# A change to a kernel

A Trainium2 kernel in raw Bass. Each change is traced through the code before it is run; then its result is given, and at the end why.

## The inputs

From the reference program:

~~~python
kernel_name = 'mk_decoder_preln_d4_seqx_r8_5f64c3'
~~~

The reference program's inputs, by name, type and shape:

~~~text
x: float32 [4, 512, 128]
ctx_1024: float32 [4, 77, 128]
mask_BxS2_bk1: bool [4, 77]
L0_attn_W_qkv: float32 [128, 2048]
L0_attn_W_z: float32 [128, 1024]
L0_attn_W_b: float32 [128, 16]
L0_attn_W_a: float32 [128, 16]
L0_attn_dt_bias: float32 [16]
L0_attn_A_log: float32 [16]
L0_attn_conv_w: float32 [2048, 4]
L0_attn_norm_w: float32 [64]
L0_attn_W_out: float32 [1024, 128]
L0_xattn_Wq: float32 [128, 128]
L0_xattn_bq: float32 [128]
L0_xattn_Wk: float32 [128, 128]
L0_xattn_bk: float32 [128]
L0_xattn_Wv: float32 [128, 128]
L0_xattn_bv: float32 [128]
L0_xattn_Wo: float32 [128, 128]
L0_xattn_bo: float32 [128]
L0_ffn_gate_w: float32 [16, 128]
L0_ffn_gate_bias: float32 [16]
L0_ffn_w1: float32 [16, 64, 128]
L0_ffn_w2: float32 [16, 128, 64]
L0_ffn_w3: float32 [16, 64, 128]
L0_ffn_ws1: float32 [64, 128]
L0_ffn_ws2: float32 [128, 64]
L0_ffn_ws3: float32 [64, 128]
L1_attn_c_attn_w: float32 [384, 128]
L1_attn_c_attn_b: float32 [384]
L1_attn_q2l_w: float32 [32, 8]
L1_attn_q2l_b: float32 [32]
L1_attn_kv2l_w: float32 [32, 8]
L1_attn_kv2l_b: float32 [32]
L1_attn_l2o_w: float32 [8, 32]
L1_attn_l2o_b: float32 [8]
L1_attn_wqk_w: float32 [32, 32]
L1_attn_wqk_b: float32 [32]
L1_attn_cproj_w: float32 [128, 128]
L1_attn_cproj_b: float32 [128]
L1_xattn_Wq: float32 [128, 128]
L1_xattn_bq: float32 [128]
L1_xattn_Wk: float32 [128, 128]
L1_xattn_bk: float32 [128]
L1_xattn_Wv: float32 [128, 128]
L1_xattn_bv: float32 [128]
L1_xattn_Wo: float32 [128, 128]
L1_xattn_bo: float32 [128]
L1_ffn_router_DE: float32 [128, 8]
L1_ffn_w1_eDF: float32 [8, 128, 352]
L1_ffn_w3_eDF: float32 [8, 128, 352]
L1_ffn_w2_eFD: float32 [8, 352, 128]
L1_ffn_ws1_DF: float32 [128, 352]
L1_ffn_ws3_DF: float32 [128, 352]
L1_ffn_ws2_FD: float32 [352, 128]
L2_attn_Wk: float32 [128, 128]
L2_attn_Wq: float32 [128, 128]
L2_attn_Wv: float32 [128, 128]
L2_attn_Wo: float32 [128, 128]
L2_attn_bo: float32 [128]
L2_attn_kln_g: float32 [8]
L2_attn_kln_b: float32 [8]
L2_attn_qln_g: float32 [8]
L2_attn_qln_b: float32 [8]
L2_xattn_Wq: float32 [128, 1024]
L2_xattn_Wkv: float32 [128, 2048]
L2_xattn_Wo: float32 [1024, 128]
L2_xattn_bo: float32 [128]
L2_ffn_Wq: float32 [128, 512]
L2_ffn_Wk: float32 [128, 512]
L2_ffn_Wv: float32 [128, 512]
L2_ffn_Wqa: float32 [128, 64]
L2_ffn_Wqb: float32 [64, 512]
L2_ffn_Wka: float32 [128, 64]
L2_ffn_Wkb: float32 [64, 512]
L2_ffn_Wg1a: float32 [128, 16]
L2_ffn_Wg1b: float32 [16, 512]
L2_ffn_bg1: float32 [512]
L2_ffn_Wg2a: float32 [128, 16]
L2_ffn_Wg2b: float32 [16, 512]
L2_ffn_bg2: float32 [512]
L2_ffn_We: float32 [128, 4]
L2_ffn_Wga: float32 [128, 64]
L2_ffn_Wgb: float32 [64, 512]
L2_ffn_norm_w: float32 [64]
L2_ffn_Wo: float32 [512, 128]
L3_attn_W_in: float32 [512, 128]
L3_attn_conv_w: float32 [256, 1, 4]
L3_attn_conv_b: float32 [256]
L3_attn_W_ssm: float32 [258, 256]
L3_attn_A_log: float32 [2]
L3_attn_D_skip: float32 [2]
L3_attn_dt_bias: float32 [2]
L3_attn_W_out: float32 [128, 256]
L3_xattn_weight: float32 [128, 128]
L3_xattn_kp_w: float32 [128, 128]
L3_xattn_kp_b: float32 [128]
L3_ffn_ln_w: float32 [128]
L3_ffn_ln_b: float32 [128]
L3_ffn_router_w: float32 [128, 8]
L3_ffn_gate_w: float32 [8, 128, 256]
L3_ffn_up_w: float32 [8, 128, 256]
L3_ffn_down_w: float32 [8, 256, 128]
L3_ffn_sh_gate: float32 [128, 256]
L3_ffn_sh_up: float32 [128, 256]
L3_ffn_sh_down: float32 [256, 128]
~~~

## The kernel

This version passes the check below. Parts that the changes do not touch are left out, as marked.

~~~python
from contextlib import ExitStack
import numpy as np
import concourse.bass as bass
from concourse import mybir
F32 = mybir.dt.float32
I32 = mybir.dt.int32
BF16 = mybir.dt.bfloat16
U8 = mybir.dt.uint8
ALU = mybir.AluOpType
ACT = mybir.ActivationFunctionType
AX = mybir.AxisListType.X
P = 128
B, T, D = 4, 512, 128
NT = T // P
S2 = 77
OUT = 7
STAGES = list(range(12))
class Core:
# ... lines 19 to 32 left out
        self.psum = ctx.enter_context(nc.psum_tensor("psum", [P, 8, 512], F32))
    def sb(self, name, shape, dt=F32):
        return self.ctx.enter_context(self.nc.sbuf_tensor(name, shape, dt))
    def pass_sem(self, name):
        s = self.ctx.enter_context(self.nc.semaphore(name))
        self.pass_sems.append(s.num)
        return s
    def sem(self, name):
        s = self.half.enter_context(self.nc.semaphore(name))
        self.half_sems.append(s.num)
# ... lines 43 to 54 left out
    def bank(self, n):
        return self.psum[:, n, :]
    def warm(self, pe, count, bank=OUT):
        for _ in range(count):
            pe.matmul(self.bank(bank), self.ident_bf[:, :], self.ident_bf[:, :].unsqueeze(1).to_broadcast([P, NT, P]),
                      start=True, stop=True)
    def project(self, pe, features, weight, first=True, last=True):
        for t in range(NT):
            ins = pe.matmul(self.psum[:, OUT, t * P:(t + 1) * P], features[:, t * P:(t + 1) * P], weight,
                            start=first and t == 0, stop=last, skip_group_check=True)
        return ins
class Chain:
    def __init__(self, engine, sem, count=0):
        self.engine, self.sem, self.count = engine, sem, count
# ... lines 69 to 72 left out
def newton_rsqrt(dve, chain, v, y, t):
    chain.link(dve.tensor_scalar(y.bitcast(I32), v.bitcast(I32), 1, None, ALU.arith_shift_right))
    chain.link(dve.tensor_scalar(y.bitcast(I32), y.bitcast(I32), -1, 0x5F3759DF, ALU.mult, ALU.add))
    for last in (False, False, True):
        chain.link(dve.scalar_tensor_tensor(out=t, in0=y, scalar=-0.5, in1=y, op0=ALU.mult, op1=ALU.mult))
        chain.link(dve.tensor_tensor(t, t, v, ALU.mult))
        chain.link(dve.scalar_tensor_tensor(out=t if last else y, in0=t, scalar=0.5 if last else 1.5, in1=y,
                                            op0=ALU.add, op1=ALU.mult))
    chain.link(dve.tensor_tensor(y, y, t, ALU.add))
class Norm:
# ... lines 83 to 106 left out
    def block(self, add, bias=None, keep=False, norm=True, turn=True, scale=None, shift=None, src=None, eps=1e-5):
        m, nc, u, h, k = self.m, self.m.nc, self.uses, self.turns, self.keeps
        src = m.x if src is None else src
        with nc.Block(no_gpsimd_drain=True) as block:
            @block.scalar
            def _(act):
                for half in range(2 if turn else 0):
                    act.wait_ge(self.xn_turned, 2 * h + half + 1)
                    act.activation(m.xnT[:, half * 2 * P:(half + 1) * 2 * P], m.psum[:, half, 0:2 * P], ACT.Identity,
                                   scale=1.0 if scale is None else scale,
                                   bias=0.0 if shift is None else shift)
            @block.tensor
            def _(pe):
                if norm:
                    m.warm(pe, 9, 2)
                    pe.wait_ge(self.chain, self.links + bool(add) + 9)
                    m.warm(pe, 6, 2)
                for half in range(2 if turn else 0):
                    for t in range(2):
                        pe.wait_ge(self.xn_ready, NT * u + 2 * half + t + 1)
                        ins = pe.transpose(m.psum[:, half, t * P:(t + 1) * P], m.xn[:, 2 * half + t, :], m.ident)
# ... lines 128 to 154 left out
        self.turns += bool(turn)
        self.keeps += bool(keep)
        self.biases += bias is not None
def rank_experts(dve, chain, score, cmp, cmp2, lower, rank, E):
# ... lines 159 to 161 left out
    chain.link(dve.tensor_tensor(cmp, of_j, of_e, ALU.is_ge))
# ... lines 163 to 166 left out
def experts_stage(m, name, w, E, inter, route, weigh_output):
# ... lines 168 to 176 left out
    first = {g: min(n for n, t in enumerate(tiles) if t[0] == g) for g in range(groups)}
    last = {g: max(n for n, t in enumerate(tiles) if t[0] == g) for g in range(groups)}
    N = len(tiles)
    with ExitStack() as ctx:
# ... lines 181 to 202 left out
        with nc.Block(no_gpsimd_drain=True) as block:
            @block.tensor
            def _(pe):
# ... lines 206 to 209 left out
                def spread(g):
                    if g == 0:
                        if weigh_output:
                            m.warm(pe, 18, 4)
                        pe.wait_ge(gate_ready, 1)
                        for t in range(NT):
                            ins = pe.transpose(m.psum[0:E, 6, t * P:(t + 1) * P], gate[:, t, :], m.ident)
                        ins.then_inc(gate_turned, 1)
                        pe.wait_ge(gateT_ready, 1)
                    if g >= 2:
                        if weigh_output:
                            pe.wait_ge(hidden_ready, first[g - 2] + 1)
# ... lines 222 to 240 left out
                for n in range(N + 1):
                    if n < N:
# ... lines 243 to 246 left out
                        elif n == first[0]:
                            spread(0)
                            spread(1)
                        elif g is not None and n == first[g] and g + 1 < groups:
# ... lines 251 to 255 left out
            def _(act):
# ... lines 257 to 265 left out
                for n in range(N):
                    if n == first[0]:
                        act.wait_ge(gate_turned, 1)
                        act.activation(gateT[:, :], m.psum[0:E, 6, :], ACT.Copy).then_inc(gateT_ready, 1)
                    silu_of(n)
            @block.vector
            def _(dve):
# ... lines 273 to 276 left out
                def weigh_input(g):
                    dve.wait_ge(spread_ready, g + 1)
                    if g >= 2:
                        dve.wait_ge(up_ready, last[g - 2] + 1)
                    dve.tensor_tensor(gated[:, g % 2, :], m.xnT[:, :], m.bank(4 + g % 2),
                                      ALU.mult).then_inc(gated_ready, 1)
                for n in range(N):
                    g, _, r = tiles[n]
                    if not weigh_output:
                        if n == first[0]:
                            weigh_input(0)
                            weigh_input(1)
                        elif g is not None and n == first[g] and g + 1 < groups:
# ... lines 290 to 302 left out
def route_grouped(m, lower16, lower4, bias):
    E, G = 16, 4
    def route(dve, chain, logits, work, cmp, gate, gate_ready):
# ... lines 306 to 308 left out
        chain.link(dve.tensor_reduce(group[:, :, 0:G], biased.rearrange("p t (g e) -> p t g e", g=G), AX, ALU.max))
        rank_experts(dve, chain, group[:, :, 0:G], cmp[:, 0, :, 0:G, 0:G], cmp[:, 1, :, 0:G, 0:G],
                     lower4, rank[:, :, 0:G], G)
        chain.link(dve.tensor_scalar(keep[:, :, 0:G], rank[:, :, 0:G], 2.0, None, ALU.is_lt))
        kept = keep[:, :, 0:G].unsqueeze(3).to_broadcast([P, NT, G, E // G])
        grouped = lambda a: a.rearrange("p t (g e) -> p t g e", g=G)
        chain.link(dve.tensor_tensor(grouped(biased), grouped(biased), kept, ALU.mult))
        chain.link(dve.tensor_scalar(group[:, :, 0:G], keep[:, :, 0:G], 1e30, -1e30, ALU.mult, ALU.add))
        chain.link(dve.tensor_tensor(grouped(biased), grouped(biased),
                                     group[:, :, 0:G].unsqueeze(3).to_broadcast([P, NT, G, E // G]), ALU.add))
# ... lines 319 to 322 left out
def route_top1(m, lower):
    E = 8
# ... lines 325 to 331 left out
H = 16
HD = D // H
def cross_attention_stage(m, name, w):
    nc = m.nc
    cut = [(0, 6), (6, 12), (12, 16)]
    with ExitStack() as ctx:
# ... lines 338 to 343 left out
        prob = sb("prob", [P, NT, H, S2])
# ... lines 345 to 347 left out
        mixed = sb("mixed", [P, T])
# ... lines 349 to 352 left out
        scores_ready = sem("scores")
# ... lines 354 to 360 left out
        mixed_ready = sem("mixed")
        chain_sem = sem("chain")
        with nc.Block(no_gpsimd_drain=True) as block:
            @block.tensor
            def _(pe):
# ... lines 366 to 371 left out
                for t in range(NT):
                    base = 3 * (t % 2)
                    if t >= 2:
                        pe.wait_ge(shifted, t - 1)
                    for n, (a, b) in enumerate(cut):
                        ins = pe.matmul(m.psum[:, base + n, 0:(b - a) * S2], qT[:, t * P:(t + 1) * P],
                                        k_heads[:, a:b, :].rearrange("p h s -> p (h s)"),
                                        start=True, stop=True)
                    ins.then_inc(scores_ready, 1)
                for t in range(NT):
                    pe.wait_ge(exps_ready, t + 1)
                    m.warm(pe, 6)
                    pe.wait_ge(probs_ready, t + 1)
                    m.warm(pe, 4)
                for h in range(H + 2):
                    if h < H:
                        if h >= 2:
                            pe.wait_ge(copied_dve if h % 2 == 0 else copied_act, h // 2)
                        for t in range(NT):
                            ins = pe.transpose(m.psum[0:S2, h % 2, t * P:(t + 1) * P],
                                               prob[:, t, h, :], m.ident)
# ... lines 393 to 399 left out
                pe.wait_ge(mixed_ready, 1)
                m.project(pe, mixed[:, :], w["wo"])
            @block.scalar
            def _(act):
# ... lines 404 to 406 left out
                for t in range(NT):
                    act.wait_ge(shifted, t + 1)
                    act.activation(prob[:, t, :, :], prob[:, t, :, :], ACT.Exp,
                                   scale=float(HD) ** -0.5).then_inc(exps_ready, 1)
                for h in range(1, H, 2):
# ... lines 412 to 414 left out
                    act.activation(turned[:, h % 3, :], m.psum[0:S2, h % 2, :], ACT.Copy).then_inc(copied_act, 1)
                act.wait_ge(mixed_psum, H)
                act.activation(mixed[:, :], m.bank(6), ACT.Copy).then_inc(mixed_ready, 1)
            @block.vector
            def _(dve):
                chain = Chain(dve, chain_sem)
                def normalise_tile(dve, chain, t):
                    dve.wait_ge(exps_ready, t + 1)
                    chain.link(dve.tensor_reduce(total[:, t, :], prob[:, t, :, :], AX, ALU.add))
                    chain.link(dve.reciprocal(total[:, t, :], total[:, t, :]))
                    dve.tensor_tensor(prob[:, t, :, :], prob[:, t, :, :],
# ... lines 426 to 433 left out
                        v[:, r:H:4, 8 * r:8 * r + 8],
                        m.psum[0:S2, 2, 0:D].rearrange("p (q r d) -> p q r d", r=4, d=HD)[:, :, r, :],
                        w["bv"].rearrange("p (q r d) -> p q r d", r=4, d=HD)[:, :, r, :], ALU.add)
                ins.then_inc(k_heads_ready, 1)
                for t in range(NT):
                    dve.wait_ge(scores_ready, t + 1)
                    base = 3 * (t % 2)
                    part = lambda n: m.psum[:, base + n, 0:(cut[n][1] - cut[n][0]) * S2].rearrange(
                        "p (h s) -> p h s", s=S2)
                    for n, (a, b) in enumerate(cut):
                        ins = dve.tensor_reduce(peak[:, t, a:b], part(n), AX, ALU.max)
                    chain.link(ins)
                    for n, (a, b) in enumerate(cut):
                        ins = dve.tensor_tensor(prob[:, t, a:b, :], part(n),
                                                peak[:, t, a:b].unsqueeze(2).to_broadcast([P, b - a, S2]),
                                                ALU.subtract)
                    ins.then_inc(shifted, 1)
                    if t >= 1:
                        normalise_tile(dve, chain, t - 1)
                normalise_tile(dve, chain, NT - 1)
                for h in range(0, H, 2):
                    dve.wait_ge(head_turned, h + 1)
                    if h >= 3:
                        dve.wait_ge(mixed_psum, h - 2)
                    dve.tensor_copy(turned[:, h % 3, :], m.psum[0:S2, h % 2, :]).then_inc(copied_dve, 1)
def stage_l0_xattn(m):
    cross_attention_stage(m, "l0_xattn", m.weights("l0_xattn"))
def stage_l1_xattn(m):
    cross_attention_stage(m, "l1_xattn", m.weights("l1_xattn"))
def causal_attention(m, name, q_of, k_of, head_of, v, ones_of, shared, mixed):
    nc = m.nc
    G, R, W, SLOTS = 4, 4, 32, 3
# ... lines 466 to 476 stand in the diff
        peak = sb("peak", [P, G, NT, R])
        coarse = sb("coarse", [P, 2, NT, R], BF16)
        shift = sb("shift", [P, 2, NT, R, W])
        shiftT = sb("shiftT", [P, G, T], BF16)
        prob = sb("prob", [P, SLOTS, R, T])
        inverse = sb("inverse", [P, T])
        one_bf = sb("one_bf", [P, P], BF16)
        cleared = sem("cleared")
        scores_ready = sem("scores")
        peak_ready = sem("peak")
        coarse_ready = sem("coarse")
        shift_ready = sem("shift")
        shift_psum = sem("shift_psum")
        shiftT_ready = sem("shiftT")
        shifted_psum = sem("shifted")
        exps_ready = sem("exps")
        causal = sem("causal")
# ... lines 494 to 514 stand in the diff
                                      k_of(g)[quad(r), 0:(i + 1) * P], start=True, stop=False)
                        for r in range(R):
                            ins = pe.matmul(m.psum[:, base + r, i * P:(i + 1) * P], m.ident_bf[:, :], m.later_bf[:, :],
# ... lines 518 to 560 stand in the diff
            def _(act):
                for n, (kind, g, i) in enumerate(steps):
# ... lines 563 to 594 stand in the diff
                        dve.tensor_copy(coarse[:, g % 2, :, :], peak[:, g, :, :]).then_inc(coarse_ready, 1)
                        dve.wait_ge(coarse_ready, g + 1)
                        if g == 0:
                            dve.wait_ge(cleared, 1)
# ... lines 599 to 612 stand in the diff
    with ExitStack() as ctx:
        sb = lambda n, shape, dt=F32: ctx.enter_context(nc.sbuf_tensor(f"{name}_{n}", shape, dt))
        sem = lambda n: m.sem(f"{name}_{n}")
        q = sb("q", [P, G, T])
        k = sb("k", [P, G, T])
        v = sb("v", [P, NT, H, 32])
        mixed = sb("mixed", [P, G, T])
        pre = ExitStack()
        psb = lambda n, shape, dt=F32: pre.enter_context(nc.sbuf_tensor(f"{name}_{n}", shape, dt))
        qkv = psb("qkv", [P, 3, T])
        latent = psb("latent", [P, 2, T])
        turned = psb("rotated", [P, 2, T])
        qkv_psum = sem("qkv_psum")
        qkv_ready = sem("qkv_ready")
        lat_psum = sem("lat_psum")
        lat_ready = sem("lat_ready")
        rot_psum = sem("rot_psum")
        rot_ready = sem("rot_ready")
        wqk_psum = sem("wqk_psum")
        wqk_read = sem("wqk_read")
        v_psum = sem("v_psum")
        v_read = sem("v_read")
        chain_sem = sem("pre_chain")
        with nc.Block(no_gpsimd_drain=True) as block:
            @block.tensor
            def _(pe):
                for n in range(3):
                    pe.matmul(m.bank(n), w["qkv"][:, n, :], m.xnT[:, :], start=True,
                              stop=True).then_inc(qkv_psum, 1)
                for n in range(2 * G + 2):
                    if n < 2 * G:
                        pe.wait_ge(qkv_ready, n // G + 1)
                        if n >= 2:
                            pe.wait_ge(lat_ready, n - 1)
                        pe.matmul(m.bank(3 + n % 2), w["q2l" if n < G else "kv2l"][:, n % G, :],
                                  qkv[:, n // G, :], start=True, stop=True).then_inc(lat_psum, 1)
                    if 1 <= n <= 2 * G:
# ... lines 650 to 654 left out
                    if 2 <= n < G + 2:
# ... lines 656 to 668 left out
            def _(act):
# ... lines 670 to 673 left out
                for n in range(2 * G):
# ... lines 675 to 677 left out
                    act.activation(latent[:, n % 2, :], m.bank(3 + n % 2), ACT.Identity,
                                   bias=w["q2l_b" if n < G else "kv2l_b"]).then_inc(lat_ready, 1)
            @block.vector
            def _(dve):
                chain = Chain(dve, chain_sem)
                for n in range(2 * G + 1):
                    if n < 2 * G:
                        dve.wait_ge(lat_ready, n + 1)
                        dve.wait_ge(rot_psum, n + 1)
                        if 2 <= n < G:
                            dve.wait_ge(wqk_psum, n - 1)
                        out = turned[:, n % 2, :] if n < G else k[:, n - G, :]
                        chain.link(dve.tensor_tensor(out, m.bank(5), m.const["sin"], ALU.mult))
                        if n >= G:
                            tmp = mixed[:, n - G, :]
# ... lines 693 to 696 left out
                    if 1 <= n <= G:
# ... lines 698 to 707 left out
        causal_attention(m, name, lambda g: q[:, g, :], lambda g: k[:, g, :], lambda g, r: 4 * g + r, v,
                         lambda g: m.const["ones"][:, 0:32], False, mixed)
        y_psum = sem("y_psum")
        y_ready = sem("y_ready")
        with nc.Block(no_gpsimd_drain=True) as block:
            @block.tensor
            def _(pe):
                for g in range(G):
                    ins = pe.matmul(m.bank(6), w["l2o"][:, g, :], mixed[:, g, :], start=g == 0, stop=g == G - 1)
# ... lines 717 to 723 left out
def stage_l2_attn(m):
    nc, w, name = m.nc, m.weights("l2_attn"), "l2_attn"
    with ExitStack() as ctx:
# ... lines 727 to 731 left out
        mixed = sb("mixed", [P, 1, T])
# ... lines 733 to 746 left out
        with nc.Block(no_gpsimd_drain=True) as block:
            @block.tensor
            def _(pe):
# ... lines 750 to 754 left out
                for link in (4, 6, 11):
                    pe.wait_ge(chain_sem, link)
                    m.warm(pe, 7, 5)
                pe.wait_ge(chain_sem, 17)
                m.warm(pe, 4, 5)
                pe.wait_ge(c_ready, 1)
                for n in range(2):
                    for t in range(NT):
                        ins = pe.transpose(m.psum[:, 3 + n, t * P:(t + 1) * P], c[:, n, t, :], m.ident)
# ... lines 764 to 773 left out
            def _(dve):
                chain = Chain(dve, chain_sem)
                chain.link(dve.memset(v[:, :, :, :], 0.0))
                for n, column in enumerate((w["k_g"], w["k_b"])):
# ... lines 778 to 805 left out
        causal_attention(m, name, lambda g: q[:, :], lambda g: k[:, g, :], lambda g, r: 4 * r + g, v,
                         lambda g: w["ones_of"][:, g, :], True, mixed)
        with nc.Block(no_gpsimd_drain=True) as block:
            @block.tensor
            def _(pe):
                m.project(pe, mixed[:, 0, :], w["wo"])
def stage_l2_xattn(m):
    nc, w, name = m.nc, m.weights("l2_xattn"), "l2_xattn"
    W, J = 64, 8
    limit = 5.0 * W ** 0.5
    with ExitStack() as ctx:
# ... lines 817 to 822 left out
        prob = sb("prob", [S2, 3, T])
        rec = sb("reciprocal", [P, 2, T])
        mixed = sb("mixed", [P, 2, T])
# ... lines 826 to 831 left out
        prob_ready = sem("prob")
        pair_psum = sem("pair")
        mixed_ready = sem("mixed")
        out_done = sem("out")
        chain_sem = sem("chain")
        with nc.Block(no_gpsimd_drain=True) as block:
            @block.tensor
            def _(pe):
# ... lines 840 to 856 left out
                def mix(h):
                    j, half = divmod(h, 2)
                    pe.wait_ge(prob_ready, h + 1)
                    if half == 0 and j >= 2:
                        pe.wait_ge(mixed_ready, j - 1)
                    a = 2 * (j % 2)
                    pe.matmul(m.bank(a), v[:, j, half, :], prob[:, h % 3, :], start=half == 0, stop=half == 1)
                    pe.matmul(m.bank(a + 1), m.const["halves"][0:S2, half, :], prob[:, h % 3, :],
                              start=half == 0, stop=half == 1).then_inc(pair_psum, 1)
                def project(j):
                    pe.wait_ge(mixed_ready, j + 1)
                    m.project(pe, mixed[:, j % 2, :], w["wo"][:, j, :], j == 0, j == J - 1).then_inc(out_done, 1)
# ... lines 869 to 880 left out
            def _(act):
                def query(j):
# ... lines 883 to 885 left out
                    act.activation(q[:, j % 2, :], m.bank(4), ACT.Copy).then_inc(q_ready, 1)
                query(0)
                for h in range(H):
# ... lines 889 to 893 left out
                    act.activation(prob[:, h % 3, :], clipped[:, h % 2, :], ACT.Exp,
                                   scale=W ** -0.5).then_inc(prob_ready, 1)
            @block.vector
            def _(dve):
                chain = Chain(dve, chain_sem)
                def quotient(dve, chain, j):
                    a = 2 * (j % 2)
                    dve.wait_ge(pair_psum, 2 * j + 2)
                    chain.link(dve.reciprocal(rec[:, j % 2, :], m.bank(a + 1)))
                    if j >= 2:
                        dve.wait_ge(out_done, j - 1)
                    dve.tensor_tensor(mixed[:, j % 2, :], m.bank(a), rec[:, j % 2, :],
                                      ALU.mult).then_inc(mixed_ready, 1)
                chain.link(dve.memset(v[:, :, :, :], 0.0))
                dve.wait_ge(kv_psum, 1)
                for half in range(2):
                    rows = m.const["halves_rows"][:, half:half + 1]
                    for n, (a, b) in enumerate(((0, 6), (6, 8))):
# ... lines 912 to 939 left out
def stage_l3_attn(m):
    nc, w, name = m.nc, m.weights("l3_attn"), "l3_attn"
    NH, NS = 2, 64
    with ExitStack() as ctx:
# ... lines 944 to 976 left out
        mixed = sem("mixed")
        y_ready = sem("y")
        chain_sem, act_chain = sem("chain"), sem("act_chain")
        last = lambda i: T - i * P
        with nc.Block(no_gpsimd_drain=True) as block:
            @block.tensor
            def _(pe):
# ... lines 984 to 986 left out
                m.warm(pe, 14)
                pe.wait_ge(xs_ready, NH)
                for n, cols in ((4, w["w_b"]), (5, w["w_c"])):
                    for c in range(NH):
                        pe.matmul(m.bank(n), cols[:, c, :], xs[:, c, :], start=c == 0, stop=c == NH - 1)
# ... lines 992 to 996 left out
                for c in range(NH):
                    for t in range(NT):
                        ins = pe.transpose(m.psum[:, c, t * P:(t + 1) * P], xs[:, c, t * P:(t + 1) * P], m.ident)
                    ins.then_inc(x_turned, 1)
                m.warm(pe, 10)
                pe.wait_ge(dt_logged, 1)
                m.warm(pe, 12)
# ... lines 1004 to 1006 left out
                for n in range(2 * NT + 1):
                    if n < 2 * NT:
                        h, i = divmod(n, NT)
# ... lines 1010 to 1012 left out
                        for k in range(i, NT):
                            pe.matmul(m.psum[:, bank, (k - i) * P:last(i)],
                                      m.const["after"] if k == i else m.const["ones"],
                                      a_from[:, h, k, 0:last(k)], start=k == i, stop=k == NT - 1)
                        rows = slice(NS * h, NS * h + NS)
                        pe.matmul(m.psum[:, bank + 1, 0:last(i)], bT[rows, i * P:(i + 1) * P],
                                  cT[rows, i * P:T], start=True, stop=True).then_inc(sums_psum, 1)
                    if n >= 1:
                        h, i = divmod(n - 1, NT)
                        pe.wait_ge(mix_ready, n)
                        pe.matmul(m.psum[:, 4 + h, i * P:T], xd[:, i, h, :], mix[:, (n - 1) % 2, 0:last(i)],
                                  start=i == 0, stop=i == NT - 1).then_inc(mixed, 1)
# ... lines 1025 to 1028 left out
            def _(act):
                chain = Chain(act, act_chain)
                for c in range(NH):
                    act.wait_ge(in_psum, c + 1)
                    act.activation(xpad[:, c, 3:3 + T], m.bank(c), ACT.Copy).then_inc(x_ready, 1)
# ... lines 1034 to 1041 left out
                act.activation(bT[:, :], m.bank(4), ACT.Copy)
                act.activation(cT[:, :], m.bank(5), ACT.Copy).then_inc(bc_ready, 1)
# ... lines 1044 to 1046 left out
                for n in range(2 * NT):
# ... lines 1048 to 1050 left out
                    act.activation(decay[:, n % 2, 0:last(n % NT)], m.psum[:, 2 * (n % 2), 0:last(n % NT)],
                                   ACT.Exp).then_inc(decay_ready, 1)
            @block.vector
            def _(dve):
# ... lines 1055 to 1067 left out
                for h in range(NH):
                    for k in range(NT):
                        ins = dve.tensor_scalar(a_from[:, h, k, 0:last(k)], m.const["upto"][:, 0:last(k)],
# ... lines 1071 to 1078 left out
                def output(h):
                    dve.wait_ge(mixed, NT * (h + 1))
# ... lines 1081 to 1085 left out
                for n in range(2 * NT):
                    i = n % NT
                    d = decay[:, n % 2, 0:last(i)]
# ... lines 1089 to 1091 left out
                    if n >= 2:
                        dve.wait_ge(mixed, n - 1)
                    dve.tensor_tensor(mix[:, n % 2, 0:last(i)], d, m.psum[:, 2 * (n % 2) + 1, 0:last(i)],
# ... lines 1095 to 1099 left out
def stage_l3_xattn(m):
    nc, w, name = m.nc, m.weights("l3_xattn"), "l3_xattn"
    with ExitStack() as ctx:
# ... lines 1103 to 1113 left out
        with nc.Block(no_gpsimd_drain=True) as block:
            @block.tensor
            def _(pe):
                pe.wait_ge(taps_ready, 1)
                for n, key in enumerate(("kernel_re", "kernel_re2", "kernel_im")):
# ... lines 1119 to 1128 left out
                for n in range(2):
                    for f in range(2):
                        m.project(pe, w["inverse"][:, 2 * n + f, :], prod[:, n, f, :], n + f == 0, n + f == 2)
            @block.scalar
            def _(act):
                act.wait_ge(wave_psum, 1)
                act.activation(kernel_f[:, 0:2, :, :],
                               m.bank(0).rearrange("p (a f d) -> p a f d", a=2, d=D), ACT.Copy)
                act.activation(kernel_f[:, 2, :, :],
                               m.psum[:, 1, 0:2 * D].rearrange("p (f d) -> p f d", d=D),
                               ACT.Copy).then_inc(kernel_ready, 1)
# ... lines 1140 to 1153 left out
def stage_l2_ffn(m):
    nc, w, name = m.nc, m.weights("l2_ffn"), "l2_ffn"
    NV, E, F, W, KD = 5, 4, 4, 64, 512
    HH = 2 * F
    with ExitStack() as ctx:
# ... lines 1159 to 1166 left out
        msb = lambda n, shape, dt=F32: mid.enter_context(nc.sbuf_tensor(f"{name}_{n}", shape, dt))
# ... lines 1168 to 1196 left out
        with nc.Block(no_gpsimd_drain=True) as block:
# ... lines 1198 to 1206 left out
            def _(act):
                act.wait_ge(low_psum, 1)
                act.activation(low_a[:, :], m.bank(0), ACT.Copy)
# ... lines 1210 to 1213 left out
            def _(dve):
# ... lines 1215 to 1224 left out
                chain.link(dve.reciprocal(top[:, :], top[:, :]))
# ... lines 1226 to 1253 left out
        DVE_READS = [j for j, u in enumerate(UNITS) if u in ("g1", "g2", "k2", "share")]
        ACT_READS = [j for j in range(NU) if j not in DVE_READS]
        def read(n):
            t, j = divmod(n, NU)
            reads, s = (DVE_READS, by_dve) if j in DVE_READS else (ACT_READS, by_act)
            return s, t * len(reads) + reads.index(j) + 1
        head = lambda h: slice(W * (h % 2), W * (h % 2) + W)
        tok = lambda t: slice(t * P, (t + 1) * P)
        with nc.Block(no_gpsimd_drain=True) as block:
            @block.tensor
            def _(pe):
# ... lines 1265 to 1277 left out
                def k2_turn(bank):
                    for f in range(F):
                        ins = pe.transpose(bank[:, tok(f)], k2[:, tok(f)], m.ident)
                    return ins
                for t in range(NT):
# ... lines 1283 to 1288 left out
                    m.warm(pe, 10)
# ... lines 1290 to 1322 left out
                    def output(f):
# ... lines 1324 to 1333 left out
                        for half in range(2):
                            h = 2 * f + half
                            ins = pe.matmul(m.psum[head(half), OUT, 0:P], v[:, W * h:W * h + W], att[:, h, :],
                                            start=t == 0, stop=True, skip_group_check=True)
# ... lines 1338 to 1350 left out
                    for f in range(F if t < NT - 1 else 0):
# ... lines 1352 to 1359 left out
                        first = 3 + 2 * (f % 2)
                        for n in range(NV):
                            dst = m.psum[:, first, tok(n)] if n < 4 else m.psum[:, first + 1, 0:P]
# ... lines 1363 to 1365 left out
            def _(pool):
                pool.memset(state[:, :, :, :], 0.0)
                for t in range(NT):
# ... lines 1369 to 1372 left out
                    pool.tensor_tensor(diag[:, :, :], over(m.ident), of(share), ALU.mult)
# ... lines 1374 to 1376 left out
                    pool.tensor_tensor(after_e[:, :, :], over(m.const["after"]), of(own),
                                       ALU.mult).then_inc(masks_ready, 1)
# ... lines 1379 to 1395 left out
            def _(act):
                chain = Chain(act, act_chain)
                def take(t, j, out, func=ACT.Copy, scale=1.0):
# ... lines 1399 to 1401 left out
                def copy_out(t, f):
                    act.wait_ge(o_psum, F * t + f + 1)
                    act.activation(outT[:, f, tok(t)], m.psum[:, OUT, 0:P], ACT.Copy).then_inc(o_read, 1)
                for t in range(NT):
# ... lines 1406 to 1423 left out
                    def exponentials(f):
# ... lines 1425 to 1430 left out
                        for sign, out, done in ((-1.0 / 16, kg, kg_ready), (1.0 / 16, qg, None)):
# ... lines 1432 to 1434 left out
                            if done is not None:
                                ins.then_inc(done, 1)
# ... lines 1437 to 1450 left out
            def _(dve):
                chain = Chain(dve, main_chain)
                for t in range(NT):
# ... lines 1454 to 1472 left out
                    chain.link(dve.reciprocal(k2_sum[:, :], k2_sum[:, :]))
# ... lines 1474 to 1515 left out
                    for f in range(F if t < NT - 1 else 0):
# ... lines 1517 to 1520 left out
                        first = 3 + 2 * (f % 2)
                        for half in range(2):
                            rows, cols = head(half), slice(W * half, W * half + W)
                            new = m.psum[rows, first, :].rearrange("p (e s) -> p e s", s=P)[:, :, cols]
                            last = m.psum[rows, first + 1, cols]
                            if t == 0:
                                dve.tensor_copy(state[rows, f, 0:4, cols], new)
                                ins = dve.tensor_copy(state[rows, f, 4, cols], last)
                            else:
                                dve.tensor_tensor(state[rows, f, 0:4, cols], state[rows, f, 0:4, cols], new, ALU.add)
                                ins = dve.tensor_tensor(state[rows, f, 4, cols], state[rows, f, 4, cols], last, ALU.add)
# ... lines 1532 to 1590 left out
def stage_l0_attn(m):
    nc, w, name = m.nc, m.weights("l0_attn"), "l0_attn"
    HV, W, F, L = 16, 64, 4, 6
# ... lines 1594 to 1597 left out
    with ExitStack() as ctx:
# ... lines 1599 to 1602 left out
        msb = lambda n, shape, dt=F32: mid.enter_context(nc.sbuf_tensor(f"{name}_{n}", shape, dt))
# ... lines 1604 to 1647 left out
        tok = lambda t: slice(t * P, (t + 1) * P)
        with nc.Block(no_gpsimd_drain=True) as block:
            @block.tensor
            def _(pe):
# ... lines 1652 to 1664 left out
                def turn_v(i):
# ... lines 1666 to 1668 left out
                    for t in range(NT):
                        ins = pe.transpose(m.psum[:, 2 + i % 2, tok(t)], vT[:, i % 2, tok(t)], m.ident)
                    ins.then_inc(v_turned, 1)
                def spread(i):
                    if i == 0:
                        pe.wait_ge(rs_ready, 1)
                        for t in range(NT):
                            ins = pe.transpose(m.psum[0:HV, 6, tok(t)], rs[:, t, :], m.ident)
# ... lines 1677 to 1711 left out
            def _(act):
# ... lines 1713 to 1719 left out
                for n in range(C + 4):
                    if n < C:
# ... lines 1722 to 1724 left out
                        act.activation(xpad[:, n % 2, 3:3 + T], m.bank(n % 2), ACT.Copy).then_inc(x_ready, 1)
# ... lines 1726 to 1732 left out
                    if n == NEWTON + 1:
                        act.wait_ge(rs_turned, 1)
                        act.activation(rsT[:, :], m.psum[0:HV, 6, :], ACT.Copy).then_inc(rsT_ready, 1)
                    if n >= 11 and n - 11 < 8:
                        i = n - 11
                        act.wait_ge(v_turned, i + 1)
                        act.activation(v[:, :, i * P:(i + 1) * P], by_tile(m.bank(2 + i % 2)),
                                       ACT.Copy).then_inc(v_copied, 1)
                act.activation(a_exp[:, :], w["a_log"], ACT.Exp)
                act.activation(g_log[:, :, :], g_log[:, :, :], ACT.Ln).then_inc(logged, 1)
                for f in range(F):
                    act.wait_ge(k_turned, f + 1)
                    act.activation(k[:, :, tok(f)], by_tile(m.bank(2 + f % 2)), ACT.Copy).then_inc(k_copied, 1)
# ... lines 1746 to 1810 left out
        part = msb("part", [P, 2, 4, 2, W])
# ... lines 1812 to 1830 left out
        part_ready = sem("part")
# ... lines 1832 to 1864 left out
        with nc.Block(no_gpsimd_drain=True) as block:
            @block.tensor
            def _(pe):
# ... lines 1868 to 1879 left out
                def turn(n, pairs):
                    for p in pairs:
                        pe.wait_ge(part0_ready, unit(n, p) + 1)
                        for i in range(2):
                            for b in BLOCKS:
                                ins = pe.matmul(m.psum[b, 4 + p % 2, W * i:W * i + W], part0[b, p % 2, i, :],
                                                w["ident_blocks"][b, :], start=True, stop=True)
                        ins.then_inc(a_turned, 1)
# ... lines 1888 to 2012 left out
            def _(act):
# ... lines 2014 to 2041 left out
                def corrected(n, pairs):
                    for p in pairs:
# ... lines 2044 to 2048 left out
                        act.activation(u_[:, p, :, :], m.psum[:, 6 + half, 256:384].rearrange("p (i v) -> p i v", i=2),
                                       ACT.Copy).then_inc(u_ready, 1)
# ... lines 2051 to 2061 left out
                def half_level(n, l):
                    b = LOW if l == L else slice(0, P)
                    for p in range(4):
# ... lines 2065 to 2067 left out
                        act.activation(ax[b, p, :, :], m.psum[b, p, 0:P].rearrange("p (i t) -> p i t", i=2),
                                       ACT.Copy).then_inc(ax_ready, 1)
# ... lines 2070 to 2138 left out
            def _(dve):
# ... lines 2140 to 2161 left out
                def turn(n, pairs):
                    one = w["ident_blocks"].unsqueeze(1).to_broadcast([P, 2, W])
                    for p in pairs:
                        u = unit(n, p)
                        dve.wait_ge(part0_ready, u + 1)
                        if n >= 2:
                            dve.wait_ge(xx_psum, at(n - 2, L, p))
                        dve.tensor_tensor(xx[:, n % 2, p, XT, :, :], one, part0[:, p % 2, :, :], ALU.subtract)
                        dve.wait_ge(a_turned, u + 1)
                        dve.tensor_tensor(xx[:, n % 2, p, X, :, :], one, heads(m.psum[:, 4 + p % 2, 0:P]),
                                          ALU.subtract).then_inc(x0_ready, 1)
# ... lines 2173 to 2235 left out
                for n in range(STEPS + 1):
                    last = n >= 1
# ... lines 2238 to 2343 left out
def program(nc, x_in, context, context_mask, x_out, packed, places):
    with ExitStack() as ctx:
# ... lines 2346 to 2368 left out
        m.ident = m.const["ident"]
# ... lines 2370 to 2394 left out
        with nc.Fori(0, B) as b:
# ... lines 2396 to 2398 left out
            with nc.Block(no_gpsimd_drain=True) as block:
# ... lines 2400 to 2409 left out
                def _(pe):
                    pe.wait_ge(ctx_loaded, 32)
                    pe.transpose(m.psum[:, 0, 0:S2], ctx_rows[:, :], m.ident[0:S2, 0:S2]).then_inc(ctx_turned, 1)
# ... lines 2413 to 2475 left out
def constants():
# ... lines 2477 to 2497 left out
    inverse = np.concatenate([back_re, back_im]).reshape(4, P, T).transpose(1, 0, 2)
# ... lines 2499 to 2504 left out
    parts = [("centred", (i[:, None] <= i[None, :]) - in_half[:, None]),
# ... lines 2506 to 2513 left out
def tiles_of(a, rows=P):
    n = -(-a.shape[0] // rows)
    out = np.zeros((P, n, a.shape[1]), np.float32)
    for t in range(n):
        part = a[t * rows:(t + 1) * rows]
# ... lines 2519 to 2642 left out
    for n, parts in lay_out(i).items():
# ... lines 2644 to 2652 left out
~~~

## The check

Each version is built for the chip and then run in the instruction-level simulator with its race detector on. The run must end, and the outputs must be finite and agree with the reference within bounds. A version can fail by a data race, a semaphore race, a deadlock, NaN or inf, wrong values, a read of memory that it has not written, or a refusal by the build. The simulator fills memory that was never written with NaN and refuses most reads of bytes that still belong to an earlier tile. The race detector takes semaphore waits and drains, with what follows from them, as order. Queue order serves between TensorE's matmuls and transposes, except in the row-tile case below; on another engine it does not order a compute instruction's write after an earlier compute instruction's read, whatever the distance. It also counts as data races, when nothing orders them, two engines on one PSUM bank and 32-partition quadrant, reads included; two matmuls from different row tiles of one tiling mode into one bank and quadrant; and two Pool instructions in which different Q7 cores both read or both write the same 16 partitions, the cores being counted from each operand's start partition. A wait on an engine's compute instruction covers its earlier compute instructions. Most reads of SBUF or PSUM bytes last written under another tensor's name are refused, padding included.

## Change 1, to the kernel above

~~~diff
--- before.py
+++ after.py
@@ -466,11 +466,14 @@
     quad = lambda r: slice(W * r, W * r + W)
     steps = []
     for g in range(G):
-        for i in range(NT):
+        for i in reversed(range(NT)):
             steps.append(("scores", g, i))
-            if g > 0 and i == 1:
+            if g > 0 and i == 2:
                 steps.append(("turn", g - 1, 0))
-    steps.append(("turn", G - 1, 0))
+    parts = [[(0, 0)], [(1, 0), (3, 3 * P)], [(2, 0)]]
+    units = [(g, part) for g in range(G) for part in parts]
+    diagonals = [sum(len(part) for _, part in units[0:u + 1]) for u in range(len(units))]
+    whole = [(0, 0, 1), (1, 1, 2), (2, 2, 3), (2, 3, 4)]
     with ExitStack() as ctx:
         sb = lambda n, shape, dt=F32: ctx.enter_context(nc.sbuf_tensor(f"{name}_{n}", shape, dt))
         sem = lambda n: m.sem(f"{name}_{n}")
@@ -494,21 +497,31 @@
         group_mixed = sem("group_mixed")
         inverse_ready = sem("inverse")
         mixed_ready = sem("mixed")
-        U = G * NT
+        U = len(units)
         mix_bank = lambda g: 4 if shared else 4 + 2 * (g % 2)
         def wait_consumed(pe, n):
             kind, g, i = steps[n]
             if kind == "scores":
-                pe.wait_ge(peak_ready, NT * g + i + 1)
+                pe.wait_ge(peak_ready, NT * g + NT - i)
             else:
                 pe.wait_ge(shiftT_ready, g + 1)
+        def used(part):
+            return max(c + T - j * P for j, c in part)
         with nc.Block(no_gpsimd_drain=True) as block:
             @block.tensor
             def _(pe):
+                def turn(g, bank):
+                    pe.wait_ge(shift_ready, g + 1)
+                    for t in range(NT):
+                        ins = pe.transpose(m.psum[:, bank, t * P:(t + 1) * P],
+                                           shift[:, g % 2, t, :, :].rearrange("p r w -> p (r w)"), m.ident)
+                    ins.then_inc(shift_psum, 1)
+                m.warm(pe, 8, 0)
                 for n, (kind, g, i) in enumerate(steps):
                     base = 4 * (n % 2)
                     if n >= 2:
                         wait_consumed(pe, n - 2)
+                        m.warm(pe, 3 if i == NT - 1 else 1, base)
                     if kind == "scores":
                         for r in range(R):
                             pe.matmul(m.psum[:, base + r, 0:(i + 1) * P], q_of(g)[quad(r), i * P:(i + 1) * P],
@@ -518,43 +531,44 @@
                                             start=False, stop=True)
                         ins.then_inc(scores_ready, 1)
                     else:
-                        pe.wait_ge(shift_ready, g + 1)
-                        for t in range(NT):
-                            ins = pe.transpose(m.psum[:, base, t * P:(t + 1) * P],
-                                               shift[:, g % 2, t, :, :].rearrange("p r w -> p (r w)"), m.ident)
-                        ins.then_inc(shift_psum, 1)
+                        turn(g, base)
                 def shifted(u):
-                    g, j = divmod(u, NT)
+                    g, part = units[u]
                     if u == 0:
-                        for n in (len(steps) - 2, len(steps) - 1):
-                            wait_consumed(pe, n)
+                        wait_consumed(pe, len(steps) - 1)
+                        m.warm(pe, 3, 0)
                         pe.wait_ge(cleared, 2)
                     else:
                         pe.wait_ge(exps_ready, u)
-                    for r in range(R):
-                        pe.matmul(m.psum[:, r, 0:T - j * P], k_of(g)[quad(r), j * P:(j + 1) * P],
-                                  q_of(g)[quad(r), j * P:T], start=True, stop=False)
-                    for r in range(R):
-                        ins = pe.matmul(m.psum[:, r, 0:T - j * P], one_bf[W * r:W * r + 2, :],
-                                        shiftT[W * r:W * r + 2, g, j * P:T], start=False, stop=True)
+                    for j, c in part:
+                        for r in range(R):
+                            pe.matmul(m.psum[:, r, c:c + T - j * P], k_of(g)[quad(r), j * P:(j + 1) * P],
+                                      q_of(g)[quad(r), j * P:T], start=True, stop=False)
+                        for r in range(R):
+                            ins = pe.matmul(m.psum[:, r, c:c + T - j * P], one_bf[W * r:W * r + 2, :],
+                                            shiftT[W * r:W * r + 2, g, j * P:T], start=False, stop=True)
                     ins.then_inc(shifted_psum, 1)
                 def mix(u):
-                    g, j = divmod(u, NT)
-                    pe.wait_ge(causal, u + 1)
-                    if not shared and j == 0 and g >= 2:
-                        pe.wait_ge(mixed_ready, g - 1)
-                    first = u == 0 if shared else j == 0
-                    last = u == U - 1 if shared else j == NT - 1
-                    for n in range(2):
-                        for r in range(R):
-                            lhsT = v[:, j, head_of(g, r), :] if n == 0 else ones_of(g)
-                            ins = pe.matmul(m.psum[quad(r), mix_bank(g) + n, j * P:T], lhsT,
-                                            prob[:, u % SLOTS, r, 0:T - j * P], start=first, stop=last,
-                                            skip_group_check=True)
+                    g, part = units[u]
+                    pe.wait_ge(causal, diagonals[u])
+                    if u == 0:
+                        pe.wait_ge(shiftT_ready, G)
+                    if not shared and u % len(parts) == 0 and g >= 2:
+                        pe.wait_ge(mixed_ready, NT * (g - 1))
+                    for j, c in part:
+                        for n in range(2):
+                            for r in range(R):
+                                lhsT = v[:, j, head_of(g, r), :] if n == 0 else ones_of(g)
+                                ins = pe.matmul(m.psum[quad(r), mix_bank(g) + n, j * P:T], lhsT,
+                                                prob[:, u % SLOTS, r, c:c + T - j * P],
+                                                start=j == 0 and (g == 0 or not shared), stop=True, skip_group_check=True)
                     ins.then_inc(group_mixed, 1)
                 for u in range(U + 2):
                     if u < U:
                         shifted(u)
+                    if u == 0:
+                        wait_consumed(pe, len(steps) - 2)
+                        turn(G - 1, 4)
                     if u >= 2:
                         mix(u - 2)
             @block.scalar
@@ -563,32 +577,35 @@
                     if kind == "turn":
                         act.wait_ge(shift_psum, g + 1)
                         act.activation(shiftT[:, g, :], m.bank(4 * (n % 2)), ACT.Copy).then_inc(shiftT_ready, 1)
-                for u in range(U):
-                    j = u % NT
+                for u, (g, part) in enumerate(units):
                     act.wait_ge(shifted_psum, u + 1)
                     if u >= SLOTS:
                         act.wait_ge(group_mixed, u - SLOTS + 1)
-                    act.activation(prob[:, u % SLOTS, :, 0:T - j * P], m.psum[:, 0:R, 0:T - j * P],
+                    act.activation(prob[:, u % SLOTS, :, 0:used(part)], m.psum[:, 0:R, 0:used(part)],
                                    ACT.Exp).then_inc(exps_ready, 1)
+                    if u == 0:
+                        act.wait_ge(shift_psum, G)
+                        act.activation(shiftT[:, G - 1, :], m.bank(4), ACT.Copy).then_inc(shiftT_ready, 1)
             @block.gpsimd
             def _(pool):
                 pool.memset(shift[:, :, :, :, :], 0.0).then_inc(cleared, 1)
                 pool.memset(one_bf[:, :], 1.0).then_inc(cleared, 1)
-                for u in range(U):
+                for u, (g, part) in enumerate(units):
                     pool.wait_ge(exps_ready, u + 1)
-                    block_ = prob[:, u % SLOTS, :, 0:P]
-                    pool.affine_select(out=block_, in_=block_, pattern=[[0, R], [1, P]], compare_op=ALU.is_ge,
-                                       fill=0.0, base=0, channel_multiplier=-1).then_inc(causal, 1)
+                    for j, c in part:
+                        block_ = prob[:, u % SLOTS, :, c:c + P]
+                        pool.affine_select(out=block_, in_=block_, pattern=[[0, R], [1, P]], compare_op=ALU.is_ge,
+                                           fill=0.0, base=0, channel_multiplier=-1).then_inc(causal, 1)
             @block.vector
             def _(dve):
                 for n, (kind, g, i) in enumerate(steps):
                     if kind != "scores":
                         continue
                     base = 4 * (n % 2)
-                    dve.wait_ge(scores_ready, NT * g + i + 1)
+                    dve.wait_ge(scores_ready, NT * g + NT - i)
                     dve.tensor_reduce(peak[:, g, i, :], m.psum[:, base:base + R, 0:(i + 1) * P], AX, ALU.max,
                                       negate=True).then_inc(peak_ready, 1)
-                    if i == NT - 1:
+                    if i == 0:
                         dve.wait_ge(peak_ready, NT * (g + 1))
                         if g >= 2:
                             dve.wait_ge(shift_psum, g - 1)
@@ -599,14 +616,18 @@
                         dve.tensor_copy(shift[:, g % 2, :, :, 0], coarse[:, g % 2, :, :])
                         dve.tensor_tensor(shift[:, g % 2, :, :, 1], peak[:, g, :, :], coarse[:, g % 2, :, :],
                                           ALU.subtract).then_inc(shift_ready, 1)
+                done = 0
                 for g in range(G - 1 if shared else 0, G):
-                    dve.wait_ge(group_mixed, NT * (g + 1))
-                    if g >= 1 and not shared:
-                        dve.wait_ge(mixed_ready, g)
-                    dve.reciprocal(inverse[:, :], m.bank(mix_bank(g) + 1)).then_inc(inverse_ready, 1)
-                    dve.wait_ge(inverse_ready, 1 if shared else g + 1)
-                    dve.tensor_tensor(mixed[:, 0 if shared else g, :], m.bank(mix_bank(g)), inverse[:, :],
-                                      ALU.mult).then_inc(mixed_ready, 1)
+                    for n, first, last in whole:
+                        cols = slice(first * P, last * P)
+                        done += 1
+                        dve.wait_ge(group_mixed, len(parts) * g + n + 1)
+                        if done > NT:
+                            dve.wait_ge(mixed_ready, done - NT)
+                        dve.reciprocal(inverse[:, cols], m.psum[:, mix_bank(g) + 1, cols]).then_inc(inverse_ready, 1)
+                        dve.wait_ge(inverse_ready, done)
+                        dve.tensor_tensor(mixed[:, 0 if shared else g, cols], m.psum[:, mix_bank(g), cols],
+                                          inverse[:, cols], ALU.mult).then_inc(mixed_ready, 1)
 def stage_l1_attn(m):
     nc, w = m.nc, m.weights("l1_attn")
     G, name = 4, "l1_attn"
~~~

### Trace

1. The diff, hunk by hunk.
- Steps: `reversed(range(NT))`, a turn after `i == 2`, no last turn in `steps`. New `parts`, `units`, `diagonals`, `whole`.
- PE front: `U = len(units)`, `wait_consumed` counts `NT * g + NT - i`, `used`, a helper `turn`, and `m.warm` on bank 0 and on `base`.
- PE back: `shifted` and `mix` per unit (banks 0-3, the mix banks, `prob` slots), the last turn into bank 4, and new waits on `causal`, `shiftT_ready` and `mixed_ready`.
- ACT: exps per unit over `used(part)`, and the last `shiftT` copy from bank 4.
- Pool: one `affine_select` per (j, c).
- DVE: reversed counts, and quotients per column block from `whole`.

2. Steps by hand. g0 gives n=0..3 (i=3,2,1,0). g1 gives 4 (i=3), 5 (i=2), 6 turn 0, 7 (i=1), 8 (i=0). Turn 1 is n=11, turn 2 is n=16, and the last step is n=18 (g3, i=0). Do the counts match? DVE skips turns and increments `peak_ready` in this order, so i=3 is increment 4g+1 and i=0 is 4g+4, which is what `NT * g + NT - i` says. `scores_ready` uses the same formula, and PE issues in the same order. The counts hold.

3. Can the shift loop deadlock? At n=6 PE waits `shift_ready` >= 1, which DVE raises after n=3. For g=2 DVE waits `shift_psum` >= 1, raised at n=6; for g=3 it waits 2, raised at n=11, before g3's first step at n=14. ACT reads `m.bank(4 * (n % 2))`, the same bank as `base` at 6, 11 and 16. No cycle forms.

4. Do the warm matmuls hit a bank being read? At n they write bank `base`, which step n-2 used, after `wait_consumed(pe, n - 2)`. For n=8 that is `shiftT_ready` >= 1, so ACT has left bank 0. The opening `m.warm(pe, 8, 0)` stands just before step 0, which writes bank 0 with no wait either, at the head of the block. Each warm closes with `stop=True`, and the scores start again with `start=True`. Nothing here races on the printed lines.

5. `shifted(0)`: `wait_consumed(pe, len(steps) - 1)` waits `peak_ready` >= 16, so banks 0-3 are read out; n=18 had waited for turn 2's copy. `shiftT` for g=0 is complete at count 1, and 3 was already seen. `one_bf` is covered by `cleared` >= 2.

6. Unit 1 puts j=1 at columns 0:384 and j=3 at 384:512 of bank r. Does j=3's `start=True` spoil j=1? The Trainium skill's PSUM page says that a first matmul clears the bank's written bits and not its data. The j=1 pair, including the `one_bf` addition, was issued earlier and is not accumulated into again. Bank r always gets row tile r. `used` gives 512, 512 and 256, and all those columns are written before the Exp.

7. Last turn into bank 4: `wait_consumed(pe, len(steps) - 2)` waits `peak_ready` >= 15, covering n=17 on banks 4-7. ACT copies bank 4 after the first Exp, and `mix(0)`, the first writer of that bank afterwards, waits `shiftT_ready` >= 4. Unit 9, the first reader of `shiftT[:, 3]`, is issued after `mix(0)`. PE raises `shifted_psum` before the turn, so ACT gets there.

8. `prob` slots: the Exp of unit u >= 3 waits `group_mixed` >= u-2, i.e. `mix(u-3)`. That mix waited `diagonals[u-3]`, with values 1, 3, 4, 5, 7, 8, ..., equal to Pool's increments through that unit. The masks fall on c:c+128, the diagonal block of each j. Slots are safe.

9. Mix arithmetic: the start is at j=0 (g=0 only when shared) and covers all 512 columns of each quadrant, so j=1, 3 and 2 accumulate. Query block 0 needs j=0; block 1 needs j=0,1; blocks 2 and 3 need all three parts. `whole` gives 0, 1, 2, 2, so each value read is final.

10. Is the bank free when DVE reads it? Take `stage_l1_attn`, `shared` False, g=0, mix banks 4 and 5. DVE waits `group_mixed` >= 1 and issues `dve.reciprocal(inverse[:, cols], m.psum[:, mix_bank(g) + 1, cols])` on bank 5, columns 0:128, all four quadrants, then a product from bank 4. `mix(1)` writes `m.psum[quad(r), mix_bank(g) + n, j * P:T]`: banks 4 and 5, columns 128:512 and 384:512, the same quadrants.

11. Does any wait hold `mix(1)` until those reads end? Its waits are `causal` >= 3, fed by Pool from `exps_ready` >= 2, fed by ACT from `shifted_psum` >= 2, fed by PE after `exps_ready` >= 1. None depends on `mixed_ready` or `inverse_ready`. PE's only wait on `mixed_ready` is guarded by `u % len(parts) == 0 and g >= 2`, so it first applies at unit 6. The other way, DVE waits only for count 1, from `mix(0)`. The pair is unordered.

12. Do disjoint columns help? The PSUM page of the Trainium skill says that a TensorE write and a VectorE read of one bank and quadrant collide even at disjoint columns, and the check counts that as a data race. Before the change, DVE waited `NT * (g + 1)`, after all the group's mixes. The same opening recurs for n=1 against unit 2. In the shared stage, unit 9's read stands against `mix(10)` on banks 4 and 5.

13. Remaining places. `inverse` reuse: `mixed_ready` >= done-4 covers the previous reader of those columns. Unit 6 waits `mixed_ready` >= 4, all of group 0, before reusing banks 4 and 5. `inverse_ready` >= done follows DVE's own increments. These close.

14. Weighing: semaphore counts, slots, masks and sums work out, and no deadlock was found. The one fault is the partial quotient reading the mix bank while PE may still write it. A missing order does not depend on the schedule, so a race detector would be expected to report it in the first causal attention stage reached, before any value is compared.

Verdict before the run: it fails with a data race (chance of passing: 4 in 100).

### Result

The version failed with a data race.

~~~text
PsumBankConflict: PSUM bank conflict (core 0): PE WRITE(psum) and the earlier DVE READ(psum) both use PSUM bank 5, partitions 0-31, and nothing orders them: the earlier instruction is DVE instruction #910 and engine PE is only synchronized with DVE instructions through #909.
Prior Instruction I-9055 : DVE Reciprocal wait:S[l1_attn_group_mixed]>=1 out=[dt.float32@l1_attn_inverse_set:[[512, 128], [1, 128]]] in=[dt.float32@psum_set+2560:[[4096, 128], [1, 128]]]  update:S[l1_attn_inverse]++1
Current Instruction I-8698 :  PE Matmult out=[dt.float32@psum_set+2688:[[4096, 32], [1, 384]]] in=[dt.float32@l1_attn_prob_set+2048:[[6144, 128], [1, 384]], dt.float32@w_const_set+386:[[3048, 128], [1, 32]]] start_tensor_calc=False stop_tensor_calc=True tile_size=(128, 32) tile_position=(0, 0) 
~~~

## Trying a fix

Step 10 found this: the message's bank 5 Reciprocal, at `l1_attn_group_mixed` >= 1 over 128 columns, is DVE #910, and the unordered Matmult of 384 columns is `mix(1)`. Each quotient must wait for all the group's mixes; this also covers `n=1` and the shared stage.

~~~diff
--- before.py
+++ after.py
@@ -622,5 +622,5 @@
                         cols = slice(first * P, last * P)
                         done += 1
-                        dve.wait_ge(group_mixed, len(parts) * g + n + 1)
+                        dve.wait_ge(group_mixed, len(parts) * (g + 1))
                         if done > NT:
                             dve.wait_ge(mixed_ready, done - NT)
~~~

Counts 3, 6, 9 and 12 each cover every mix of a group, so no later mix of that group meets the reads. The next group uses the other bank pair, and group g >= 2 already waits for `mixed_ready` >= 4(g-1). Unit 6 needs group 0's quotients, which need only units 0 to 2, so no cycle forms. The shared stage waits for 12, the last count. A second fault hidden behind the first remains the main risk. Chance of passing: 89 in 100.

The patched version passed the check.

The run confirms that the wait for `len(parts) * (g + 1)` orders each quotient after its group's mixes; the patched version was not run on a chip. The patch cures the fault. It gives up the overlap of the first two quotient blocks with later mixes and leaves `n` in that loop unused. "Each quotient must wait for all the group's mixes" is too strong: making the later mixes wait for the reads would order the pair too.

## Why change 1 failed

The PSUM page of the Trainium skill decides it: access is guarded per bank and 32-partition quadrant, so disjoint columns do not help. Before the change the wait for `NT * (g + 1)` kept DVE's reads behind the group's last mix. On a chip, accesses that overlap in time would do harm: the page reports `PSUM_COLLISION`, status 1004, and wrong data for colliding readers.

The trace in hindsight. The trace's verdict was right. Steps 10 to 12 decided it, and they hold: the same banks, the wait of 1 on `group_mixed`, and no path from DVE back to `mix(1)`. The patched version keeps the reversed steps, warms, packed units, late turn and the column blocks of `whole`. Its pass supports steps 2 to 8, the sums of step 9 and the `inverse` and `mixed_ready` counts of step 13 in the simulator. It does not test step 9's claim that a block is final after an early part, since every block now waits for the whole group. Step 12's case of n=1, and its shared-stage case, follow from the same lines, but no run shows either one failing.

To carry over. When a consumer's single wait for a finished PSUM group is split into earlier waits per column block, check whether the producer still writes other columns of the same bank and quadrants. Final values in the columns read do not make the read safe.
